# A change to a kernel

A Trainium2 kernel in raw Bass for eight cores. Each change is traced through the code before it is run; then its result is given, and at the end why.

## The inputs

From the reference program:

~~~python
kernel_name = 'mk_seq_postln_d1_jaxref_2048_d8f579'
~~~

The reference program's inputs, by name, type and shape, before any split over the cores:

~~~text
L0_attn_x: float32 [2, 4096, 2048]
L0_attn_wq_down: float32 [1536, 2048]
L0_attn_wq_up: float32 [2048, 1536]
L0_attn_wq_rope: float32 [1024, 1536]
L0_attn_q_norm_w: float32 [1536]
L0_attn_wkv_down: float32 [512, 2048]
L0_attn_kv_norm_w: float32 [512]
L0_attn_wkv_up: float32 [4096, 512]
L0_attn_wk_rope: float32 [64, 2048]
L0_attn_wo: float32 [2048, 2048]
L0_ffn_router_weight: float32 [8, 2048]
L0_ffn_sh_gate: float32 [8192, 2048]
L0_ffn_sh_up: float32 [8192, 2048]
L0_ffn_sh_down: float32 [2048, 8192]
L0_ffn_r_gate: float32 [1024, 2048]
L0_ffn_r_up: float32 [1024, 2048]
L0_ffn_r_down: float32 [2048, 1024]
~~~

## The kernel

This version passes the check below. Parts that the changes do not touch are left out, as marked.

~~~python
import numpy as np
from contextlib import ExitStack
import concourse.bass as bass
import concourse.mybir as mybir
from concourse.bass_utils import run_bass_kernel_spmd
F32 = mybir.dt.float32
BF16 = mybir.dt.bfloat16
I32 = mybir.dt.int32
AX = mybir.AxisListType.X
AF = mybir.ActivationFunctionType
ALU = mybir.AluOpType
NH, DN, DR, DV = 16, 128, 64, 128
QR, KVR, D = 1536, 512, 2048
S = 4096
TOK = 1024
EPS_RMS, EPS_LN = 1e-6, 1e-5
PI = float(np.pi)
LN1E4 = float(np.log(10000.0))
NDC = D // 128
NRC = QR // 128
NKC = KVR // 128
NGI = 72
NGR = NGI // 8
NT = TOK // 128
NG = 20
SCALE = float(1.0 / np.sqrt(DN + DR))
class Step:
    def __init__(self, eng, h):
        self.eng, self.h, self.n = eng, h, 0
    def done(self, inst):
        inst.then_inc(self.h, 1)
        self.n += 1
        self.eng.wait_ge(self.h, self.n)
def sincos_steps(vec, step, red, shifted, k_int, k_f, sin_dst, cos_dst, s_red):
    for dst, off in ((sin_dst, 0.0), (cos_dst, PI / 2)):
        step.done(vec.tensor_scalar(shifted, red, off, 0.0, ALU.add, ALU.add))
        step.done(vec.tensor_scalar(k_f, shifted, PI, 1.0 / (2 * PI),
                                    ALU.add, ALU.mult))
        step.done(vec.tensor_copy(k_int, k_f))
        step.done(vec.tensor_copy(k_f, k_int))
        step.done(vec.tensor_scalar(k_f, k_f, 2 * PI, 0.0, ALU.mult, ALU.add))
        step.done(vec.tensor_tensor(dst, shifted, k_f, ALU.subtract))
        step.done(vec.tensor_scalar(k_f, dst, PI, 2 * PI, ALU.is_gt, ALU.mult))
        step.done(vec.tensor_tensor(dst, dst, k_f, ALU.subtract))
        step.done(vec.tensor_scalar(k_f, dst, -PI, 2 * PI, ALU.is_lt, ALU.mult))
        vec.tensor_tensor(dst, dst, k_f, ALU.add).then_inc(s_red, 1)
def build_nc():
    nc = bass.Bass("TRN2", target_bir_lowering=False)
    ten, vec, sca, gps, syn = nc.tensor, nc.vector, nc.scalar, nc.gpsimd, nc.sync
    def din(name, shape):
        return nc.dram_tensor(name, shape, F32, kind="ExternalInput").ap()
    xo = din("xo", [8, 128, NDC * 128])
    xzh = din("xz", [24, 128, NDC * 128])
# ... lines 54 to 68 left out
    posk = din("posk", [128, 32])
    pos = din("pos", [1, TOK])
    out_ = nc.dram_tensor("out", [TOK, D], F32, kind="ExternalOutput").ap()
    qspn = nc.dram_tensor("qspn", [NH, 128, TOK], BF16, kind="Internal").ap()
    qspp = nc.dram_tensor("qspp", [NH, DR, TOK], BF16, kind="Internal").ap()
    wku_r = wku.rearrange("(c p) o -> p c o", p=128)
    st = ExitStack()
    with st:
        def sem(name):
            return st.enter_context(nc.semaphore(name))
        def sb(name, shape, dt, stack=st):
            return stack.enter_context(nc.sbuf_tensor(name, shape, dt))
        def ps(name, shape, stack=st):
            return stack.enter_context(nc.psum_tensor(name, shape, F32))
# ... lines 83 to 88 left out
        iota_t = sb("iota_t", [128, 128], F32)
        ident = sb("ident", [128, 128], BF16)
        s_const = sem("s_const")
        s_iota = sem("s_iota")
        s_freq = sem("s_freq")
        s_ident = sem("s_ident")
        s_stage = sem("s_stage")
        n_stage = [0]
        def stage_end():
            vec.tensor_copy(bar_s[:, 0:1], bar_s[:, 1:2]).then_inc(s_stage, 1)
            sca.activation(bar_s[:, 2:3], bar_s[:, 1:2], AF.Copy).then_inc(s_stage, 1)
            for e in (ten, gps, syn):
                e.nop().then_inc(s_stage, 1)
            n_stage[0] += 5
            for e in (ten, vec, sca, gps, syn):
                e.wait_ge(s_stage, n_stage[0])
        OH = sb("OH", [128, NH * TOK], BF16)
        W = sb("W", [128, 32768], BF16)
# ... lines 107 to 111 left out
        def sbA(name, shape, dt):
            return sb(name, shape, dt, stA)
        cost = sbA("cost", [128, TOK], F32)
        sint = sbA("sint", [128, TOK], F32)
        rsb = sbA("rsb", [128, TOK], F32)
        qpe = [sbA("qpe_e", [128, TOK], F32), sbA("qpe_o", [128, TOK], F32)]
        tC = sbA("tC", [128, TOK], F32)
        tD = sbA("tD", [128, TOK], I32)
# ... lines 120 to 123 left out
        post_sb = sbA("post_sb", [128, 32], F32)
# ... lines 125 to 145 left out
        wkg0 = W[:, 20480:21504]
        xo4 = OH[:].rearrange("p (t c k) -> p t c k", t=8, c=NDC)
        pkv = [ps(f"pkvA{i}", [128, 1024], stA) for i in range(2)]
        ptr = [ps(f"ptrA{i}", [128, 512], stA) for i in range(2)]
        pss = [ps(f"pssA{i}", [128, 512], stA) for i in range(2)]
        p_small = sem("p_small")
        p_ifr = sem("p_ifr")
        p_if = sem("p_if")
        p_step = sem("p_step")
        p_trd = sem("p_trd")
        p_sin = sem("p_sin")
        p_krm = sem("p_krm")
        p_xo = [sem(f"p_xo{i}") for i in range(8)]
# ... lines 159 to 182 left out
        a_qu = sem("a_qu")
        a_qe = sem("a_qe")
        a_spn = [sem(f"a_spn{i}") for i in range(4)]
        def qbank(g):
            return pkv[g // 2 % 2][:, (g % 2) * 512:(g % 2) * 512 + 512]
        def a_sp():
            syn.dma_start(post_sb[:], posk).then_inc(p_small, 16)
            syn.dma_start(qnw_sb[:], qnw).then_inc(p_small, 16)
            syn.dma_start(knb[:], knw.partition_broadcast(128)).then_inc(p_small, 16)
            syn.dma_start(rsb[:], pos.partition_broadcast(128)).then_inc(p_small, 16)
            syn.wait_ge(s_freq, 4)
            for q in range(4):
                syn.dma_start(ifq128[32 * q:32 * q + 32, 0:1], ifq[:]).then_inc(p_if, 16)
            for g4 in range(4):
                syn.wait_ge(a_rp, g4 + 1)
                for hh in range(4):
                    for half in range(2):
                        syn.dma_start(qspp[4 * g4 + hh][32 * half:32 * half + 32, :],
                                      rpb[half][32 * hh:32 * hh + 32, :]
                                      ).then_inc(a_spp, 16)
            for h in range(NH):
                for tt in range(2):
                    g = 2 * h + tt
                    syn.wait_ge(a_qe, g + 1)
                    syn.dma_start(qspn[h, :, tt * 512:(tt + 1) * 512],
                                  stg_n[g % 4][:]).then_inc(a_spn[g % 4], 16)
            syn.wait_ge(a_spp, 16 * 32)
            for i in range(4):
                syn.wait_ge(a_spn[i], 16 * 2 * NH // 4)
        def a_pool():
            gps.iota(ifr[:], [[1, 32]], channel_multiplier=0,
                     allow_small_or_imprecise_dtypes=True).then_inc(s_iota, 1)
            gps.iota(ifq[:], [[0, 1]], channel_multiplier=1,
                     allow_small_or_imprecise_dtypes=True).then_inc(s_iota, 1)
            def load_own(t):
                gps.dma_start(OH[:, t * 2048:t * 2048 + 2048], xo[t]).then_inc(p_xo[t], 16)
            def load_wu(h):
                if h >= 4:
                    gps.wait_ge(a_qu, 2 * (h - 4) + 2)
                gps.dma_start(wu_sl[h % 4], wqu[h]).then_inc(p_wu[h % 4], 16)
            def load_wr(g4):
                if g4 >= 2:
                    gps.wait_ge(a_ru, 2 * (g4 - 2) + 2)
                gps.dma_start(wr_sl[g4 % 2], wqr[g4]).then_inc(p_wr[g4 % 2], 16)
            load_own(0)
            for q in range(4):
                gps.dma_start(wkv[:, q * 2304:q * 2304 + 2304],
                              wkvh[q]).then_inc(p_wkv[q], 16)
            gps.iota(iota_t[:], [[1, 128]], channel_multiplier=-1,
                     allow_small_or_imprecise_dtypes=True).then_inc(s_iota, 1)
            gps.memset(ones_b[:], 1.0).then_inc(s_const, 1)
            gps.memset(bar_s[:], 0.0).then_inc(s_const, 1)
            gps.memset(epsk[:], EPS_RMS).then_inc(s_const, 1)
            gps.memset(epsq[:], EPS_RMS / SCALE ** 2).then_inc(s_const, 1)
            for b in range(8):
                if b:
# ... lines 239 to 261 left out
        def a_pe():
            ten.wait_ge(s_const, 4)
            ten.wait_ge(s_ident, 1)
            def latents(c):
                b, i = c // 4, c % 4
# ... lines 267 to 284 left out
                mm.then_inc(p_mm, 1)
            def turn(c):
                ten.wait_ge(p_nrm, c + 1)
                if c >= 2:
                    ten.wait_ge(p_te, c - 1)
                dst = ptr[c % 2][:].bitcast(BF16)
                for rc in range(NKC):
                    ten.transpose(dst[:, rc * 128:rc * 128 + 128],
                                  kvn[c % 2][:, rc * 128:rc * 128 + 128], ident[:])
                ten.transpose(dst[0:64, 512:640], krn[c % 2][:], ident[:]
                              ).then_inc(p_tr, 1)
# ... lines 296 to 343 left out
            ten.matmul(pss[1][:], ones_b[:], sqb[1][:], start=False,
                       stop=True).then_inc(a_ss, 1)
            for r in range(8):
                g4, half = r // 2, r % 2
# ... lines 348 to 374 left out
        def a_act():
            def turned(c):
                sca.wait_ge(p_tr, c + 1)
                sca.activation(
                    kvc_bf[:].rearrange("p (r s) -> p r s", r=NKC)[:, :, c * 128:c * 128 + 128],
                    ptr[c % 2][:].bitcast(BF16)[:, 0:512].rearrange("p (r k) -> p r k", r=NKC),
                    AF.Copy)
                sca.activation(kr_bf[0:64, c * 128:c * 128 + 128],
                               ptr[c % 2][:].bitcast(BF16)[0:64, 512:640],
                               AF.Copy).then_inc(p_te, 1)
            def sines(n):
                for k, dst in enumerate((sint, cost)):
                    sca.wait_ge(p_trd, 2 * n + k + 1)
                    sca.activation(dst[:], dst[:], AF.Sin).then_inc(p_sin, 1)
            sca.wait_ge(s_freq, 3)
            sca.activation(ifq[:], ifa[:], AF.Exp).then_inc(s_freq, 1)
            sca.wait_ge(p_ifr, 3)
            sca.activation(ifr[:], ifra[:], AF.Exp).then_inc(p_ifr, 1)
            sines(0)
            sca.wait_ge(s_const, 4)
            for c in range(32):
                kv2 = pkv[c % 2][:].rearrange("p (a k) -> p a k", a=2)[:, :, 0:256]
                sca.wait_ge(p_kr, c + 1)
                sca.activation(sqk[:].rearrange("p (a k) -> p a k", a=2), kv2, AF.Square,
                               accum_out=ssk[:, c:c + 1]).then_inc(p_sq, 1)
                sca.wait_ge(p_sq, c + 1)
                sca.activation(sdk[:, c:c + 1], ssk[:, c:c + 1], AF.Sqrt, bias=epsk[:],
                               scale=1.0 / KVR).then_inc(p_rt, 1)
                if c:
                    turned(c - 1)
            turned(31)
            sca.wait_ge(p_small, 64)
            for g in range(2 * NRC):
                rc, tt = g // 2, g % 2
                sca.wait_ge(a_mm, g + 1)
                o = rc * TOK + tt * 512
                sca.activation(qc_bf[:, o:o + 512], qbank(g), AF.Copy,
                               scale=qnw_sb[:, rc:rc + 1])
                if g >= 2:
                    sca.wait_ge(a_ss, g - 1)
                sca.activation(sqb[g % 2][:], qbank(g), AF.Square).then_inc(a_ev, 1)
                if g == 18:
                    sines(1)
            for tt in range(2):
                sca.wait_ge(a_ss, 2 * NRC - 1 + tt)
                sca.activation(rsb[:, tt * 512:tt * 512 + 512], pss[tt][:], AF.Sqrt,
                               bias=epsq[:],
                               scale=1.0 / QR / SCALE ** 2).then_inc(a_rt, 1)
            for r in range(8):
                sca.wait_ge(a_ru, r + 1)
                if r >= 2:
                    sca.wait_ge(a_rp, r // 2)
                sca.activation(qpe[r % 2][:], pkv[r % 2][:], AF.Copy).then_inc(a_re, 1)
                if r == 1:
                    for k in range(16):
                        sca.wait_ge(p_bld, k + 1)
                        o = k % 8 * 512
                        sca.activation((V0 if k >= 8 else K0)[:, o:o + 512], ptr[k % 2][:],
                                       AF.Copy).then_inc(p_ble, 1)
        def a_dve():
            step = Step(vec, p_step)
            c_hi = float(np.float32(LN1E4 / 32.0))
            def tables():
                sincos_steps(vec, step, qpe[0][:], qpe[1][:], tD[:], tC[:],
                             sint[:], cost[:], p_trd)
            vec.wait_ge(s_iota, 2)
            for src, fa, fb, done in ((ifq, ifa, ifb, s_freq), (ifr, ifra, ifrb, p_ifr)):
                vec.tensor_scalar(fa[:], src[:], -c_hi, 0.0, ALU.mult,
                                  ALU.add).then_inc(done, 1)
                vec.tensor_scalar(fb[:], src[:], c_hi - LN1E4 / 32.0, 0.0, ALU.mult,
                                  ALU.add).then_inc(done, 1)
                vec.wait_ge(done, 2)
                vec.tensor_tensor(fa[:], fa[:], fb[:], ALU.add).then_inc(done, 1)
            vec.wait_ge(p_small, 64)
            vec.wait_ge(p_ifr, 4)
            step.done(vec.tensor_tensor(
                qpe[0][:].rearrange("p (c f) -> p c f", f=32),
                post_sb[:].unsqueeze(2).to_broadcast([128, 32, 32]),
                ifr[:].unsqueeze(1).to_broadcast([128, 32, 32]), ALU.mult))
            tables()
            vec.wait_ge(s_iota, 3)
            vec.tensor_scalar(ident[:], iota_t[:], 0.0, 1.0, ALU.is_equal,
                              ALU.mult).then_inc(s_ident, 1)
            vec.wait_ge(p_sin, 2)
            for c in range(32):
                kv3 = pkv[c % 2][:].rearrange("p (a k) -> p a k", a=2)
                k2 = kv3[:, :, 256:288]
                f = slice(c * 32, c * 32 + 32)
                vec.wait_ge(p_mm, c + 1)
                if c >= 2:
                    vec.wait_ge(p_tr, c - 1)
                vec.tensor_tensor(kct[:].rearrange("p (a k) -> p a k", a=2), k2,
                                  cost[:, f].unsqueeze(1).to_broadcast([128, 2, 32]),
                                  ALU.mult)
                vec.tensor_tensor(
                    kst[:].rearrange("p (a k) -> p a k", a=2), k2,
                    sint[:, f].unsqueeze(1).to_broadcast([128, 2, 32]),
                    ALU.mult).then_inc(p_kr, 1)
                vec.wait_ge(p_kr, c + 1)
# ... lines 474 to 477 left out
                vec.wait_ge(p_rt, c + 1)
                step.done(vec.reciprocal(rsk[:, c:c + 1], sdk[:, c:c + 1]))
                vec.scalar_tensor_tensor(
                    kvn[c % 2][:].rearrange("p (a k) -> p a k", a=2), kv3[:, :, 0:256],
                    rsk[:, c:c + 1], knb[:].rearrange("p (a k) -> p a k", a=2),
                    ALU.mult, ALU.mult).then_inc(p_nrm, 1)
            vec.wait_ge(p_if, 64)
            step.done(vec.tensor_scalar(qpe[0][:], rsb[:], ifq128[:, 0:1], 0.0, ALU.mult,
                                        ALU.add))
            tables()
            for tt in range(2):
                vec.wait_ge(a_rt, tt + 1)
                r = rsb[:, tt * 512:tt * 512 + 512]
                vec.reciprocal(r, r).then_inc(a_rs, 1)
            vec.wait_ge(a_rs, 2)
            vec.wait_ge(p_sin, 4)
            vec.tensor_tensor(cost[:], cost[:], rsb[:], ALU.mult)
            step.done(vec.tensor_tensor(sint[:], sint[:], rsb[:], ALU.mult))
            rt1, rt2 = tC[:, 0:512], tC[:, 512:1024]
            for g4 in range(4):
                vec.wait_ge(a_re, 2 * g4 + 2)
                if g4:
                    vec.wait_ge(a_spp, 16 * 8 * g4)
                for bk in range(2):
                    c = slice(bk * 512, bk * 512 + 512)
                    vec.tensor_tensor(rt1, qpe[0][:, c], cost[:, c], ALU.mult)
                    step.done(vec.tensor_tensor(rt2, qpe[1][:, c], sint[:, c], ALU.mult))
                    step.done(vec.tensor_tensor(rpb[0][:, c], rt1, rt2, ALU.subtract))
                    vec.tensor_tensor(rt1, qpe[0][:, c], sint[:, c], ALU.mult)
                    step.done(vec.tensor_tensor(rt2, qpe[1][:, c], cost[:, c], ALU.mult))
                    last = vec.tensor_tensor(rpb[1][:, c], rt1, rt2, ALU.add)
                    if bk == 0:
# ... lines 510 to 524 left out
        def sbC(name, shape, dt):
            return sb(name, shape, dt, stC)
        KT = [K0] + [sbC(f"KT{i}", [128, S], BF16) for i in range(2)]
        VK = [V0] + [sbC(f"VK{i}", [128, S], BF16) for i in range(2)]
        wkg = [sbC(f"wkgC{i}", [128, NKC * 256], BF16) for i in range(2)]
        def buf(h):
            return 1 + h % 2 if h else 0
        qn_sl = [sbC(f"qnC{i}", [128, TOK], BF16) for i in range(2)]
        qp_sl = [sbC(f"qpC{i}", [128, TOK], BF16) for i in range(2)]
        P = [sbC(f"P{i}", [128, 1024], BF16) for i in range(3)]
# ... lines 535 to 568 left out
        for h in range(NH):
            for t in range(8, 0, -1):
                G = (t + 1) // 2
                for g in range(G):
                    groups.append((h, t, g, G, min(1024, t * 512 - g * 1024), 8 * h + 8 - t))
        NGRP = len(groups)
        def col(n):
            return (groups[n][0] % 2) * NG + n % NG
        def tile_cols(n):
            c = col(n)
            return slice(c - groups[n][3] + 1, c + 1)
        def ends_tile(n):
            return 0 <= n < NGRP and groups[n][2] == groups[n][3] - 1
        def side_job(n):
            if n >= NGRP:
                return None
            h, k = n // NG, n % NG
            if k < 16 and h + 1 < NH:
                return (h + 1, k)
            if k == 16 and h >= 1:
                return (h - 1, 16)
            return None
# ... lines 591 to 595 left out
        def c_sp():
            def load_q(h):
                if h >= 2:
                    syn.wait_ge(c_s, NG * (h - 1))
                syn.dma_start(qn_sl[h % 2][:], qspn[h]).then_inc(c_qn[h % 2], 16)
                syn.dma_start(qp_sl[h % 2][0:64, :], qspp[h]).then_inc(c_qp[h % 2], 16)
            for h in range(NH):
                load_q(h)
        def c_pool():
            def load_wkg(h):
                if h >= 3:
                    gps.wait_ge(c_b, side_no[h - 2, 15] + 1)
                gps.dma_start(wkg[h % 2][:].rearrange("p (c o) -> p c o", c=NKC),
                              wku_r[:, :, h * 256:(h + 1) * 256]
                              ).then_inc(c_wkg[h % 2], 16)
# ... lines 611 to 621 left out
        def c_pe():
            def build(h, k, dst):
                w = wkg[h % 2]
                ten.wait_ge(c_wkg[h % 2], 16 * ((h + 1) // 2))
# ... lines 626 to 663 left out
            def side(n):
                if side_job(n) is None:
                    return
                h, k = side_job(n)
                m = side_no[h, k]
                if m:
                    ten.wait_ge(c_be, m)
                mm = turn_outputs(h) if k == 16 else build(h, k, pB[:])
                mm.then_inc(c_b, 1)
            def turn_outputs(h):
                for i in range(2):
                    ten.wait_ge(c_on[i], 4 * (h + 1))
                for i in range(8):
                    mm = ten.transpose(pB[:].bitcast(BF16)[:, i * 128:i * 128 + 128],
                                       on[h % 2][:, i * 128:i * 128 + 128], ident[:])
                return mm
            def turn(n):
                width = groups[n][4]
                ten.wait_ge(c_exp, n + 1)
                if n:
                    ten.wait_ge(c_te, n)
                for b in range(width // 128):
                    mm = ten.transpose(pT[:].bitcast(BF16)[:, b * 128:b * 128 + 128],
                                       P[n % 3][:, b * 128:b * 128 + 128], ident[:])
                mm.then_inc(c_t, 1)
# ... lines 689 to 715 left out
        def c_act():
            def side_copy(m_key):
                h, k = m_key
                m = side_no[m_key]
                sca.wait_ge(c_b, m + 1)
                if k < 8:
                    dst, src = KT[buf(h)][:, k * 512:k * 512 + 512], pB[:]
                elif k < 16:
                    dst, src = VK[buf(h)][:, (k - 8) * 512:(k - 8) * 512 + 512], pB[:]
                else:
                    dst, src = OH[:, h * TOK:(h + 1) * TOK], pB[:].bitcast(BF16)
                sca.activation(dst, src, AF.Copy).then_inc(c_be, 1)
            n_wgt = 0
            for n in range(NGRP + 3):
                if side_job(n):
                    side_copy(side_job(n))
                if n < NGRP:
# ... lines 733 to 738 left out
                    if ends_tile(n) and G > 1:
                        n_wgt += 1
                        sca.wait_ge(c_top, n_wgt)
                        sca.activation(fac[:, tile_cols(n)], nmx[:, tile_cols(n)], AF.Exp,
                                       bias=top[:, tile % 16:tile % 16 + 1],
                                       scale=-1.0).then_inc(c_wgt, 1)
                if ends_tile(n - 3):
                    h, t, g, G, width, tile = groups[n - 3]
# ... lines 747 to 749 left out
                    if G > 1:
                        sca.activation(acc[tile % 2][:], pO[tile % 2][:, 0:128], AF.Copy,
                                       scale=fac[:, c:c + 1]).then_inc(c_o1, 1)
                    else:
                        sca.activation(on[h % 2][:, (t - 1) * 128:t * 128],
                                       pO[tile % 2][:, 0:128], AF.Copy,
                                       scale=fac[:, c:c + 1]).then_inc(c_on[tile % 2], 1)
            side_copy((NH - 1, 16))
        def c_dve():
# ... lines 759 to 761 left out
            for n in range(NGRP + 3):
                if n < NGRP:
# ... lines 764 to 766 left out
                    vec.tensor_reduce(nmx[:, c:c + 1], pS[n % 2][:, 0:width], AX, ALU.max,
                                      negate=True).then_inc(c_max, 1)
                    if ends_tile(n) and G > 1:
                        vec.wait_ge(c_max, n + 1)
                        vec.tensor_reduce(top[:, tile % 16:tile % 16 + 1],
                                          nmx[:, tile_cols(n)], AX,
                                          ALU.min).then_inc(c_top, 1)
                if 0 <= n - 2 < NGRP:
                    width = groups[n - 2][4]
# ... lines 776 to 778 left out
                if ends_tile(n - 1):
# ... lines 780 to 791 left out
                    else:
                        vec.wait_ge(c_exp, n)
                        vec.reciprocal(fac[:, cc], ssum[:, cc]).then_inc(c_fac, 1)
                if ends_tile(n - 3) and groups[n - 3][3] > 1:
                    h, t, g, G, width, tile = groups[n - 3]
# ... lines 797 to 813 left out
        xs = sb("xs", [128, NT * D], F32)
# ... lines 815 to 818 left out
        mv = sb("mv", [128, NT * 2], F32)
        sdv = sb("sdv", [128, NT], F32)
        rst = sb("rst", [128, NT], F32)
        nmr = sb("nmr", [128, NT], F32)
        lg = sb("lg", [128, NT * 8], F32)
        lgh = sb("lgh", [128, NT * 8], F32)
        tmk = sb("tmk", [128, NT * 8], F32)
        m1 = sb("m1", [128, NT], F32)
        m2 = sb("m2", [128, NT], F32)
        cmb = sb("cmb", [128, NT], F32)
        rwt = [stg[i][:].bitcast(F32) for i in range(2)]
        pg = [ps(f"pg{i}", [128, 512]) for i in range(2)]
        pu = [ps(f"pu{i}", [128, 512]) for i in range(2)]
        pd4 = ps("pd4", [128, 2048])
        x1T3 = x1T[:].rearrange("p (c t) -> p c t", c=NDC)
        t_xs = [sem(f"t_xs{i}") for i in range(NT)]
        t_wom = sem("t_wom")
        t_res = sem("t_res")
        t_st = sem("t_st")
        t_sd = sem("t_sd")
        t_rt = sem("t_rt")
        t_stg = sem("t_stg")
        t_tr = sem("t_tr")
        t_xt = sem("t_xt")
        t_x1 = sem("t_x1")
        t_gu = [sem(f"t_gu{i}") for i in range(4)]
        t_wd = [sem(f"t_wd{i}") for i in range(4)]
# ... lines 846 to 849 left out
        t_h = sem("t_h")
        t_lg = sem("t_lg")
        t_step = sem("t_step")
        t_m2 = sem("t_m2")
        t_e2 = sem("t_e2")
        t_cmb = sem("t_cmb")
        t_dm = sem("t_dm")
        t_acc = sem("t_acc")
        t_y = sem("t_y")
        t_out = sem("t_out")
        steps = [(0, 0), (1, 0), (0, 1), (1, 1)]
        steps += [(gi, tt) for gi in range(2, NGI) for tt in range(2)]
        step_no = {s: n for n, s in enumerate(steps)}
        N_LG = 128
        logits_after = []
        left = N_LG
        for gi, tt in steps:
            k = left if (gi, tt) == (15, 1) else min(left, 5 - tt) if gi >= 2 else 0
            logits_after.append(k)
            left -= k
        def down_after(gi, tt):
            if (gi, tt) == (15, 1):
                return 0
            return gi // 8 - 1 if tt == 1 and gi >= 16 and gi % 8 == 0 else None
        def down_blocks(g):
            if g < NGR - 1:
                return [(db, i) for db in range(4) for i in range(NT)]
            return [(db, i) for i in range(NT) for db in range(4)]
        def down_no(g, db, i):
            return 32 * g + (db * NT + i if g < NGR - 1 else 4 * i + db)
        def pd(n):
            return pd4[:, (n % 4) * 512:(n % 4) * 512 + 512]
        def gu(gi):
            return W[:, (gi % 4) * 4096:(gi % 4 + 1) * 4096]
        def wd(u):
            return W[:, (4 + u % 4) * 4096:(5 + u % 4) * 4096]
        def xtile(i, a=0, b=D):
            return xs[:, i * D + a:i * D + b]
        def t_sp():
# ... lines 889 to 891 left out
            for r in range(16):
                e, half = r // 2, r % 2
                if r < 2:
                    syn.wait_ge(t_tr, 2 * NT)
                else:
                    syn.wait_ge(t_lg, 8 * (r - 2) + 8)
                syn.dma_start(
                    rwt[half],
                    rw[e:e + 1, half * 1024:half * 1024 + 1024].partition_broadcast(128)
                ).then_inc(t_rw[half], 16)
            for i in range(NT):
                syn.wait_ge(t_y, i + 1)
                syn.dma_start(out_[i * 128:(i + 1) * 128, :],
                              xtile(i)).then_inc(t_out, 16)
            syn.wait_ge(t_out, 16 * NT)
        def t_pool():
            def load_gu(gi):
                gps.dma_start(gu(gi), wgu[gi]).then_inc(t_gu[gi % 4], 16)
            def load_wd(u):
                gps.dma_start(wd(u), wdn[u]).then_inc(t_wd[u % 4], 16)
# ... lines 912 to 926 left out
        def t_pe():
            def turn(i):
                ten.wait_ge(t_stg, i + 1)
                for p in range(2):
                    if i:
                        ten.wait_ge(t_xt, 2 * i + p - 1)
                    for c in range(8):
                        o = (8 * p + c) * 128
                        mm = ten.transpose(pg[p][:].bitcast(BF16)[:, c * 128:c * 128 + 128],
                                           stg[i % 2][:, o:o + 128], ident[:])
                    mm.then_inc(t_tr, 1)
            for db in range(4):
                ten.wait_ge(t_wo[db], 16)
                for i in range(NT):
                    n = db * NT + i
# ... lines 942 to 945 left out
                            pd(n), OH[:, h * TOK + i * 128:h * TOK + i * 128 + 128],
                            W[:, db * 8192 + h * 512:db * 8192 + h * 512 + 512],
                            start=(h == 0), stop=(h == NH - 1))
                    mm.then_inc(t_wom, 1)
                    if db == 3 and i >= 2:
                        turn(i - 2)
            turn(NT - 2)
            turn(NT - 1)
            def gate_up(gi, tt):
                n = step_no[gi, tt]
                w = n % 2
                ten.wait_ge(t_gu[gi % 4], 16 * (gi // 4 + 1))
                if n < 4:
                    ten.wait_ge(t_xt, 2 * NT)
                for half, bank in enumerate((pg[w], pu[w])):
                    if n >= 2:
                        ten.wait_ge(t_h if half else t_silu, n - 1)
                    for dc in range(NDC):
                        o = half * 2048 + dc * 128
                        mm = ten.matmul(
                            bank[:], gu(gi)[:, o:o + 128],
                            x1T[:, dc * TOK + tt * 512:dc * TOK + tt * 512 + 512],
                            start=(dc == 0), stop=(dc == NDC - 1))
                    mm.then_inc(t_up if half else t_gate, 1)
            def down(g):
                for db, i in down_blocks(g):
                    n = down_no(g, db, i)
                    u = 4 * g + db
                    ten.wait_ge(t_wd[u % 4], 16 * (u // 4 + 1))
                    ten.wait_ge(t_h, step_no[8 * g + 7, i // 4] + 1)
                    if n >= 4:
                        ten.wait_ge(t_acc, n - 3)
                    else:
                        ten.wait_ge(t_cmb, 1)
                    for ic in range(8):
                        o = (g % 2) * 8192 + ic * TOK + i * 128
                        mm = ten.matmul(pd(n), OH[:, o:o + 128],
                                        wd(u)[:, ic * 512:ic * 512 + 512],
                                        start=(ic == 0), stop=(ic == 7))
                    mm.then_inc(t_dm, 1)
            for gi, tt in steps:
                gate_up(gi, tt)
                g = down_after(gi, tt)
# ... lines 989 to 991 left out
        def t_act():
            def turned(i):
                for p in range(2):
                    sca.wait_ge(t_tr, 2 * i + p + 1)
                    sca.activation(
                        x1T3[:, 8 * p:8 * p + 8, i * 128:(i + 1) * 128],
                        pg[p][:].bitcast(BF16).rearrange("p (c t) -> p c t", c=8),
                        AF.Copy).then_inc(t_xt, 1)
            for i in range(NT):
                if i >= 3:
                    turned(i - 3)
                sca.wait_ge(t_st, i + 1)
                sca.activation(sdv[:, i:i + 1], sdv[:, i:i + 1],
                               AF.Sqrt).then_inc(t_sd, 1)
                sca.wait_ge(t_stg, i + 1)
                sca.activation(xtile(i), xtile(i), AF.Identity, bias=nmr[:, i:i + 1],
                               scale=rst[:, i:i + 1]).then_inc(t_x1, 1)
            for i in range(NT - 3, NT):
                turned(i)
            for n, (gi, tt) in enumerate(steps):
                sca.wait_ge(t_gate, n + 1)
                if n >= 2:
                    sca.wait_ge(t_h, n - 1)
                sca.activation(gs[n % 2][:], pg[n % 2][:], AF.Silu).then_inc(t_silu, 1)
                if (gi, tt) == (15, 1):
                    sca.wait_ge(t_m2, 1)
                    sca.activation(m2[:], m2[:], AF.Exp).then_inc(t_e2, 1)
            for i in range(NT):
                sca.wait_ge(t_st, NT + i + 1)
                sca.activation(sdv[:, i:i + 1], sdv[:, i:i + 1],
                               AF.Sqrt).then_inc(t_sd, 1)
                sca.wait_ge(t_rt, NT + i + 1)
                sca.activation(xtile(i), xtile(i), AF.Identity, bias=nmr[:, i:i + 1],
                               scale=rst[:, i:i + 1]).then_inc(t_y, 1)
        def t_dve():
            step = Step(vec, t_step)
            def row_norm(i, k):
                step.done(vec.bn_aggr(mv[:, 2 * i:2 * i + 2],
                                      stats[:, i * 24:i * 24 + 24]))
                vec.tensor_scalar(sdv[:, i:i + 1], mv[:, 2 * i + 1:2 * i + 2], 1.0,
                                  EPS_LN, ALU.mult, ALU.add).then_inc(t_st, 1)
                vec.wait_ge(t_sd, NT * k + i + 1)
                step.done(vec.reciprocal(rst[:, i:i + 1], sdv[:, i:i + 1]))
                vec.tensor_scalar(nmr[:, i:i + 1], mv[:, 2 * i:2 * i + 1],
                                  rst[:, i:i + 1], -1.0, ALU.mult,
                                  ALU.mult).then_inc(t_rt, 1)
            for db in range(4):
                for i in range(NT):
# ... lines 1040 to 1048 left out
                    if db == 3:
                        row_norm(i, 0)
                        vec.wait_ge(t_rt, i + 1)
                        if i >= 2:
                            vec.wait_ge(t_tr, 2 * i - 2)
                        vec.tensor_scalar(stg[i % 2][:], xtile(i),
                                          mv[:, 2 * i:2 * i + 1], rst[:, i:i + 1],
                                          ALU.subtract, ALU.mult).then_inc(t_stg, 1)
            def logits_part(n):
                r, i = n // 8, n % 8
                e, half = r // 2, r % 2
                q = i * 8 + e
                vec.wait_ge(t_rw[half], 16 * (r // 2 + 1))
                if n < NT:
                    vec.wait_ge(t_x1, i + 1)
                if n >= 2:
                    vec.wait_ge(t_lg, n - 1)
                o = (n % 2) * 1024
                vec.scalar_tensor_tensor(
                    pd4[:, o:o + 1024], xtile(i, half * 1024, half * 1024 + 1024), 1.0,
                    rwt[half], ALU.mult, ALU.mult,
                    accum_out=(lg if half else lgh)[:, q:q + 1]).then_inc(t_lg, 1)
            def weights_of_routed():
                l3 = lg[:].rearrange("p (i e) -> p i e", e=8)
                t3 = tmk[:].rearrange("p (i e) -> p i e", e=8)
                vec.wait_ge(t_lg, N_LG)
                step.done(vec.tensor_tensor(lg[:], lg[:], lgh[:], ALU.add))
                step.done(vec.reduce_max(m1[:], l3, axis=AX))
                step.done(vec.tensor_tensor(t3, l3, m1[:].unsqueeze(2).to_broadcast(
                    [128, NT, 8]), ALU.subtract))
                step.done(vec.tensor_scalar(lgh[:], tmk[:], 0.0, -1e30, ALU.is_ge,
                                            ALU.mult))
                step.done(vec.tensor_tensor(tmk[:], tmk[:], lgh[:], ALU.add))
                vec.reduce_max(m2[:], t3, axis=AX).then_inc(t_m2, 1)
                vec.wait_ge(t_e2, 1)
                step.done(vec.tensor_scalar(m1[:], m2[:], 1.0, 0.0, ALU.add, ALU.add))
                step.done(vec.reciprocal(m1[:], m1[:]))
                step.done(vec.tensor_tensor(m2[:], m2[:], m1[:], ALU.mult))
                vec.tensor_tensor(cmb[:], m1[:], m2[:], ALU.add).then_inc(t_cmb, 1)
            def down(g):
                for db, i in down_blocks(g):
                    n = down_no(g, db, i)
                    vec.wait_ge(t_dm, n + 1)
                    xd = xtile(i, db * 512, db * 512 + 512)
                    if g < NGR - 1:
                        vec.tensor_tensor(xd, xd, pd(n), ALU.add).then_inc(t_acc, 1)
                        continue
                    vec.wait_ge(t_cmb, 1)
                    vec.scalar_tensor_tensor(xd, pd(n), cmb[:, i:i + 1], xd, ALU.mult,
                                             ALU.add).then_inc(t_acc, 1)
                    vec.wait_ge(t_acc, n + 1)
                    step.done(vec.bn_stats(
                        stats[:, i * 24 + db * 6:i * 24 + db * 6 + 6], xd))
                    if db == 3:
                        row_norm(i, 1)
            n_lg = 0
            for n, (gi, tt) in enumerate(steps):
# ... lines 1106 to 1109 left out
                o = (gi // 8 % 2) * 8192 + (gi % 8) * TOK + tt * 512
                vec.tensor_tensor(OH[:, o:o + 512], gs[n % 2][:], pu[n % 2][:],
                                  ALU.mult).then_inc(t_h, 1)
                for _ in range(logits_after[n]):
                    logits_part(n_lg)
                    n_lg += 1
                if (gi, tt) == (15, 1):
                    weights_of_routed()
                g = down_after(gi, tt)
                if g is not None:
                    down(g)
            down(NGR - 1)
        for part in (t_sp, t_pool, t_pe, t_act, t_dve):
            part()
    return nc
def _qrope_perm():
    idx = []
    for g4 in range(4):
        for h in range(4 * g4, 4 * g4 + 4):
            idx.append(h * 64 + np.arange(0, 64, 2))
        for h in range(4 * g4, 4 * g4 + 4):
            idx.append(h * 64 + np.arange(1, 64, 2))
    return np.concatenate(idx)
def _gate_up(gate, up):
    def blocks(w):
        n = w.shape[0] // 128
        return w.reshape(n, 128, NDC, 128).transpose(0, 3, 2, 1)
    return np.stack([blocks(gate), blocks(up)], axis=2)
def _slabs(w, n):
    c, o = w.shape
    return np.ascontiguousarray(
        w.reshape(c // 128, 128, o // n, n).transpose(2, 1, 0, 3)).reshape(o // n, 128, -1)
def _chunks(x):
    n, d = x.shape
    return np.ascontiguousarray(
        x.reshape(n // 128, 128, d // 128, 128).transpose(0, 3, 2, 1)
    ).reshape(n // 128, 128, -1)
def kernel(**inp):
    f32 = lambda k: np.asarray(inp["L0_" + k], dtype=np.float32)
    x = np.ascontiguousarray(f32("attn_x"))
    T = lambda a: np.ascontiguousarray(a.T)
# ... lines 1151 to 1174 left out
    for core in range(8):
        b, j = core // 4, core % 4
        chunks = [4 * (t - 1) + j for t in range(1, 9)]
        cols = np.concatenate([np.arange(c * 128, c * 128 + 128) for c in chunks])
# ... lines 1179 to 1203 left out
    for core in range(8):
        b, cols = cols_l[core]
# ... lines 1206 to 1208 left out
~~~

## The check

Each version is built for the chip and then run in the instruction-level simulator with its race detector on. The run must end, and the outputs must be finite and agree with the reference within bounds. A version can fail by a data race, a semaphore race, a deadlock, NaN or inf, wrong values, a read of memory that it has not written, or a refusal by the build. The simulator fills memory that was never written with NaN and refuses most reads of bytes that still belong to an earlier tile.

## Change 1, to the kernel above

~~~diff
--- before.py
+++ after.py
@@ -34,16 +34,26 @@
 def sincos_steps(vec, step, red, shifted, k_int, k_f, sin_dst, cos_dst, s_red):
     for dst, off in ((sin_dst, 0.0), (cos_dst, PI / 2)):
         step.done(vec.tensor_scalar(shifted, red, off, 0.0, ALU.add, ALU.add))
+        yield
         step.done(vec.tensor_scalar(k_f, shifted, PI, 1.0 / (2 * PI),
                                     ALU.add, ALU.mult))
+        yield
         step.done(vec.tensor_copy(k_int, k_f))
+        yield
         step.done(vec.tensor_copy(k_f, k_int))
+        yield
         step.done(vec.tensor_scalar(k_f, k_f, 2 * PI, 0.0, ALU.mult, ALU.add))
+        yield
         step.done(vec.tensor_tensor(dst, shifted, k_f, ALU.subtract))
+        yield
         step.done(vec.tensor_scalar(k_f, dst, PI, 2 * PI, ALU.is_gt, ALU.mult))
+        yield
         step.done(vec.tensor_tensor(dst, dst, k_f, ALU.subtract))
+        yield
         step.done(vec.tensor_scalar(k_f, dst, -PI, 2 * PI, ALU.is_lt, ALU.mult))
+        yield
         vec.tensor_tensor(dst, dst, k_f, ALU.add).then_inc(s_red, 1)
+        yield
 def build_nc():
     nc = bass.Bass("TRN2", target_bir_lowering=False)
     ten, vec, sca, gps, syn = nc.tensor, nc.vector, nc.scalar, nc.gpsimd, nc.sync
@@ -149,6 +159,7 @@
         ptr = [ps(f"ptrA{i}", [128, 512], stA) for i in range(2)]
         pss = [ps(f"pssA{i}", [128, 512], stA) for i in range(2)]
         p_small = sem("p_small")
+        p_post = sem("p_post")
         p_ifr = sem("p_ifr")
         p_if = sem("p_if")
         p_step = sem("p_step")
@@ -186,7 +197,7 @@
         def qbank(g):
             return pkv[g // 2 % 2][:, (g % 2) * 512:(g % 2) * 512 + 512]
         def a_sp():
-            syn.dma_start(post_sb[:], posk).then_inc(p_small, 16)
+            syn.dma_start(post_sb[:], posk).then_inc(p_post, 16)
             syn.dma_start(qnw_sb[:], qnw).then_inc(p_small, 16)
             syn.dma_start(knb[:], knw.partition_broadcast(128)).then_inc(p_small, 16)
             syn.dma_start(rsb[:], pos.partition_broadcast(128)).then_inc(p_small, 16)
@@ -214,6 +225,8 @@
                      allow_small_or_imprecise_dtypes=True).then_inc(s_iota, 1)
             gps.iota(ifq[:], [[0, 1]], channel_multiplier=1,
                      allow_small_or_imprecise_dtypes=True).then_inc(s_iota, 1)
+            gps.iota(iota_t[:], [[1, 128]], channel_multiplier=-1,
+                     allow_small_or_imprecise_dtypes=True).then_inc(s_iota, 1)
             def load_own(t):
                 gps.dma_start(OH[:, t * 2048:t * 2048 + 2048], xo[t]).then_inc(p_xo[t], 16)
             def load_wu(h):
@@ -228,8 +241,6 @@
             for q in range(4):
                 gps.dma_start(wkv[:, q * 2304:q * 2304 + 2304],
                               wkvh[q]).then_inc(p_wkv[q], 16)
-            gps.iota(iota_t[:], [[1, 128]], channel_multiplier=-1,
-                     allow_small_or_imprecise_dtypes=True).then_inc(s_iota, 1)
             gps.memset(ones_b[:], 1.0).then_inc(s_const, 1)
             gps.memset(bar_s[:], 0.0).then_inc(s_const, 1)
             gps.memset(epsk[:], EPS_RMS).then_inc(s_const, 1)
@@ -382,15 +393,15 @@
                 sca.activation(kr_bf[0:64, c * 128:c * 128 + 128],
                                ptr[c % 2][:].bitcast(BF16)[0:64, 512:640],
                                AF.Copy).then_inc(p_te, 1)
-            def sines(n):
+            def sines(n, cols):
                 for k, dst in enumerate((sint, cost)):
                     sca.wait_ge(p_trd, 2 * n + k + 1)
-                    sca.activation(dst[:], dst[:], AF.Sin).then_inc(p_sin, 1)
+                    sca.activation(dst[:, cols], dst[:, cols], AF.Sin).then_inc(p_sin, 1)
             sca.wait_ge(s_freq, 3)
             sca.activation(ifq[:], ifa[:], AF.Exp).then_inc(s_freq, 1)
             sca.wait_ge(p_ifr, 3)
             sca.activation(ifr[:], ifra[:], AF.Exp).then_inc(p_ifr, 1)
-            sines(0)
+            sines(0, slice(0, 512))
             sca.wait_ge(s_const, 4)
             for c in range(32):
                 kv2 = pkv[c % 2][:].rearrange("p (a k) -> p a k", a=2)[:, :, 0:256]
@@ -402,8 +413,10 @@
                                scale=1.0 / KVR).then_inc(p_rt, 1)
                 if c:
                     turned(c - 1)
+                if c == 12:
+                    sines(1, slice(512, 1024))
             turned(31)
-            sca.wait_ge(p_small, 64)
+            sca.wait_ge(p_small, 48)
             for g in range(2 * NRC):
                 rc, tt = g // 2, g % 2
                 sca.wait_ge(a_mm, g + 1)
@@ -414,7 +427,7 @@
                     sca.wait_ge(a_ss, g - 1)
                 sca.activation(sqb[g % 2][:], qbank(g), AF.Square).then_inc(a_ev, 1)
                 if g == 18:
-                    sines(1)
+                    sines(2, slice(0, 1024))
             for tt in range(2):
                 sca.wait_ge(a_ss, 2 * NRC - 1 + tt)
                 sca.activation(rsb[:, tt * 512:tt * 512 + 512], pss[tt][:], AF.Sqrt,
@@ -434,10 +447,12 @@
         def a_dve():
             step = Step(vec, p_step)
             c_hi = float(np.float32(LN1E4 / 32.0))
-            def tables():
-                sincos_steps(vec, step, qpe[0][:], qpe[1][:], tD[:], tC[:],
-                             sint[:], cost[:], p_trd)
-            vec.wait_ge(s_iota, 2)
+            def tables(cc):
+                return sincos_steps(vec, step, qpe[0][:, cc], qpe[1][:, cc], tD[:, cc],
+                                    tC[:, cc], sint[:, cc], cost[:, cc], p_trd)
+            vec.wait_ge(s_iota, 3)
+            vec.tensor_scalar(ident[:], iota_t[:], 0.0, 1.0, ALU.is_equal,
+                              ALU.mult).then_inc(s_ident, 1)
             for src, fa, fb, done in ((ifq, ifa, ifb, s_freq), (ifr, ifra, ifrb, p_ifr)):
                 vec.tensor_scalar(fa[:], src[:], -c_hi, 0.0, ALU.mult,
                                   ALU.add).then_inc(done, 1)
@@ -445,16 +460,16 @@
                                   ALU.add).then_inc(done, 1)
                 vec.wait_ge(done, 2)
                 vec.tensor_tensor(fa[:], fa[:], fb[:], ALU.add).then_inc(done, 1)
-            vec.wait_ge(p_small, 64)
+            vec.wait_ge(p_post, 16)
             vec.wait_ge(p_ifr, 4)
             step.done(vec.tensor_tensor(
                 qpe[0][:].rearrange("p (c f) -> p c f", f=32),
                 post_sb[:].unsqueeze(2).to_broadcast([128, 32, 32]),
                 ifr[:].unsqueeze(1).to_broadcast([128, 32, 32]), ALU.mult))
-            tables()
-            vec.wait_ge(s_iota, 3)
-            vec.tensor_scalar(ident[:], iota_t[:], 0.0, 1.0, ALU.is_equal,
-                              ALU.mult).then_inc(s_ident, 1)
+            for _ in tables(slice(0, 512)):
+                pass
+            second = tables(slice(512, 1024))
+            vec.wait_ge(p_small, 48)
             vec.wait_ge(p_sin, 2)
             for c in range(32):
                 kv3 = pkv[c % 2][:].rearrange("p (a k) -> p a k", a=2)
@@ -481,16 +496,22 @@
                     kvn[c % 2][:].rearrange("p (a k) -> p a k", a=2), kv3[:, :, 0:256],
                     rsk[:, c:c + 1], knb[:].rearrange("p (a k) -> p a k", a=2),
                     ALU.mult, ALU.mult).then_inc(p_nrm, 1)
+                if 1 <= c <= 10:
+                    next(second)
+                    next(second)
+                if c == 15:
+                    vec.wait_ge(p_sin, 4)
             vec.wait_ge(p_if, 64)
             step.done(vec.tensor_scalar(qpe[0][:], rsb[:], ifq128[:, 0:1], 0.0, ALU.mult,
                                         ALU.add))
-            tables()
+            for _ in tables(slice(0, 1024)):
+                pass
             for tt in range(2):
                 vec.wait_ge(a_rt, tt + 1)
                 r = rsb[:, tt * 512:tt * 512 + 512]
                 vec.reciprocal(r, r).then_inc(a_rs, 1)
             vec.wait_ge(a_rs, 2)
-            vec.wait_ge(p_sin, 4)
+            vec.wait_ge(p_sin, 6)
             vec.tensor_tensor(cost[:], cost[:], rsb[:], ALU.mult)
             step.done(vec.tensor_tensor(sint[:], sint[:], rsb[:], ALU.mult))
             rt1, rt2 = tC[:, 0:512], tC[:, 512:1024]
@@ -831,6 +852,8 @@
         pu = [ps(f"pu{i}", [128, 512]) for i in range(2)]
         pd4 = ps("pd4", [128, 2048])
         x1T3 = x1T[:].rearrange("p (c t) -> p c t", c=NDC)
+        jk = sb("jk", [128, 1024], BF16)
+        pt2 = [pg[1], pu[1]]
         t_xs = [sem(f"t_xs{i}") for i in range(NT)]
         t_wom = sem("t_wom")
         t_res = sem("t_res")
@@ -861,10 +884,11 @@
         steps += [(gi, tt) for gi in range(2, NGI) for tt in range(2)]
         step_no = {s: n for n, s in enumerate(steps)}
         N_LG = 128
+        ROUTED = (44, 1)
         logits_after = []
         left = N_LG
-        for gi, tt in steps:
-            k = left if (gi, tt) == (15, 1) else min(left, 5 - tt) if gi >= 2 else 0
+        for n in range(len(steps)):
+            k = min(left, 2) if n >= 10 else 0
             logits_after.append(k)
             left -= k
         def down_after(gi, tt):
@@ -932,7 +956,7 @@
                         ten.wait_ge(t_xt, 2 * i + p - 1)
                     for c in range(8):
                         o = (8 * p + c) * 128
-                        mm = ten.transpose(pg[p][:].bitcast(BF16)[:, c * 128:c * 128 + 128],
+                        mm = ten.transpose(pt2[p][:].bitcast(BF16)[:, c * 128:c * 128 + 128],
                                            stg[i % 2][:, o:o + 128], ident[:])
                     mm.then_inc(t_tr, 1)
             for db in range(4):
@@ -949,14 +973,12 @@
                     mm.then_inc(t_wom, 1)
                     if db == 3 and i >= 2:
                         turn(i - 2)
-            turn(NT - 2)
-            turn(NT - 1)
             def gate_up(gi, tt):
                 n = step_no[gi, tt]
                 w = n % 2
                 ten.wait_ge(t_gu[gi % 4], 16 * (gi // 4 + 1))
-                if n < 4:
-                    ten.wait_ge(t_xt, 2 * NT)
+                if n < 2:
+                    ten.wait_ge(t_xt, NT if n == 0 else 2 * NT)
                 for half, bank in enumerate((pg[w], pu[w])):
                     if n >= 2:
                         ten.wait_ge(t_h if half else t_silu, n - 1)
@@ -967,6 +989,8 @@
                             x1T[:, dc * TOK + tt * 512:dc * TOK + tt * 512 + 512],
                             start=(dc == 0), stop=(dc == NDC - 1))
                     mm.then_inc(t_up if half else t_gate, 1)
+                    if n == 0:
+                        turn(NT - 2 + half)
             def down(g):
                 for db, i in down_blocks(g):
                     n = down_no(g, db, i)
@@ -975,8 +999,6 @@
                     ten.wait_ge(t_h, step_no[8 * g + 7, i // 4] + 1)
                     if n >= 4:
                         ten.wait_ge(t_acc, n - 3)
-                    else:
-                        ten.wait_ge(t_cmb, 1)
                     for ic in range(8):
                         o = (g % 2) * 8192 + ic * TOK + i * 128
                         mm = ten.matmul(pd(n), OH[:, o:o + 128],
@@ -995,25 +1017,27 @@
                     sca.wait_ge(t_tr, 2 * i + p + 1)
                     sca.activation(
                         x1T3[:, 8 * p:8 * p + 8, i * 128:(i + 1) * 128],
-                        pg[p][:].bitcast(BF16).rearrange("p (c t) -> p c t", c=8),
+                        pt2[p][:].bitcast(BF16).rearrange("p (c t) -> p c t", c=8),
                         AF.Copy).then_inc(t_xt, 1)
             for i in range(NT):
-                if i >= 3:
-                    turned(i - 3)
                 sca.wait_ge(t_st, i + 1)
                 sca.activation(sdv[:, i:i + 1], sdv[:, i:i + 1],
                                AF.Sqrt).then_inc(t_sd, 1)
-                sca.wait_ge(t_stg, i + 1)
-                sca.activation(xtile(i), xtile(i), AF.Identity, bias=nmr[:, i:i + 1],
-                               scale=rst[:, i:i + 1]).then_inc(t_x1, 1)
-            for i in range(NT - 3, NT):
+                if i >= 2:
+                    turned(i - 2)
+            for i in range(NT - 2, NT):
                 turned(i)
             for n, (gi, tt) in enumerate(steps):
                 sca.wait_ge(t_gate, n + 1)
                 if n >= 2:
                     sca.wait_ge(t_h, n - 1)
                 sca.activation(gs[n % 2][:], pg[n % 2][:], AF.Silu).then_inc(t_silu, 1)
-                if (gi, tt) == (15, 1):
+                if n < NT:
+                    sca.wait_ge(t_rt, n + 1)
+                    sca.wait_ge(t_stg, n + 1)
+                    sca.activation(xtile(n), xtile(n), AF.Identity, bias=nmr[:, n:n + 1],
+                                   scale=rst[:, n:n + 1]).then_inc(t_x1, 1)
+                if (gi, tt) == ROUTED:
                     sca.wait_ge(t_m2, 1)
                     sca.activation(m2[:], m2[:], AF.Exp).then_inc(t_e2, 1)
             for i in range(NT):
@@ -1061,11 +1085,10 @@
                 vec.wait_ge(t_rw[half], 16 * (r // 2 + 1))
                 if n < NT:
                     vec.wait_ge(t_x1, i + 1)
-                if n >= 2:
-                    vec.wait_ge(t_lg, n - 1)
-                o = (n % 2) * 1024
+                if n:
+                    vec.wait_ge(t_lg, n)
                 vec.scalar_tensor_tensor(
-                    pd4[:, o:o + 1024], xtile(i, half * 1024, half * 1024 + 1024), 1.0,
+                    jk[:], xtile(i, half * 1024, half * 1024 + 1024), 1.0,
                     rwt[half], ALU.mult, ALU.mult,
                     accum_out=(lg if half else lgh)[:, q:q + 1]).then_inc(t_lg, 1)
             def weights_of_routed():
@@ -1113,7 +1136,7 @@
                 for _ in range(logits_after[n]):
                     logits_part(n_lg)
                     n_lg += 1
-                if (gi, tt) == (15, 1):
+                if (gi, tt) == ROUTED:
                     weights_of_routed()
                 g = down_after(gi, tt)
                 if g is not None:
~~~

### Trace

1. Hunks in order.
- `sincos_steps` becomes a generator of 20 yields.
- `p_post` takes over the `post_sb` load; `p_small` falls to three DMAs.
- The `iota_t` iota moves ahead of the Pool loads.
- `sines(n, cols)` runs three times, so `p_sin` ends at 6 and `p_trd` at 6. The call at `c == 12` is new.
- DVE builds `ident` first, the tables for columns 0:512 next, and 512:1024 inside the c loop.
- The tail adds `jk` (2 KiB) and `pt2 = [pg[1], pu[1]]`.
- Logits become two per step from step 10, and `ROUTED = (44, 1)`.
- The last two `turn` calls go inside `gate_up` step 0, and the `t_xt` waits change.
- PE `down` loses its `t_cmb` wait.
- The ACT normalisation of `xtile` moves into the step loop.
- `logits_part` writes `jk` under `t_lg >= n`.

2. Load counts. `p_small` gets 16 each from `qnw_sb`, `knb` and `rsb`, and both waits are 48. `p_post` gets 16 before `post_sb` is read. `s_iota` gets three Pool increments and the only printed wait is 3, which covers `ifr`, `ifq` and `iota_t`. No partial count is used, so this closes.

3. Does the generator finish before its consumers? `next(second)` twice for c = 1..10 makes 20 calls, hence 20 instructions. Instruction 10 raises `p_trd` to 3 at c = 5, and instruction 20 raises it to 4 at c = 10. ACT at c = 12 waits for 3 and 4. DVE reaches c = 10 needing from ACT no count later than `p_rt` 11, so there is no cycle. DVE at the end of c = 15 waits `p_sin` 4; c = 16 is the first to read column 512. The third table raises `p_trd` to 5 and 6, which `sines(2, ...)` awaits, and `p_sin >= 6` precedes the product with `rsb`. In-place Sin on 0:512 is disjoint from the DVE writes at 512:1024. This closes.

4. Are the transposes safe in `pg[1]` and `pu[1]`? Step 0 has w = 0 and writes `pg[0]`, `pu[0]`, so `turn(6)` and `turn(7)` use other banks. Step 0 waits `t_xt >= 8`, meaning turns 0..3, exactly the tokens 0..511 of tt = 0. Step 1 uses `pg[1]`, `pu[1]` after `t_xt >= 16`, when every transpose has been evacuated. Inside `turn(6)` the waits are 11 and 12, matching the evacuations of turn 5. Step 2 follows on the same PE queue. No bank conflict appears.

5. Can the startup deadlock? ACT at i does Sqrt, then `turned(i-2)`. DVE row i = 7 needs `t_tr >= 12`, i.e. turn 5, which PE issues after output-projection row 7. `turn(6)` needs `t_stg` 7, and ACT runs `turned(6)` and `turned(7)` before the step loop. Of the turns, the gate half of PE step 0 needs only 0..3. There is no printed cycle.

6. The moved normalisation. ACT at steps 0..7 waits `t_rt n+1` and `t_stg n+1`, so the DVE read of `xtile(n)` for `stg` is over. Logit parts 0..7 run in steps 10..13 and wait `t_x1`. Later reads and `down` follow all eight waits. This closes.

7. The removed `t_cmb` wait. `pd4` no longer holds logits scratch. Its prior readers are DVE's projection evacuations, issued before any `t_h` increment. PE `down(0)` waits `t_h >= step_no[7, 0] + 1`, raised by later DVE work. This closes.

8. `jk`: `scalar_tensor_tensor` writes bf16 SBUF, with `accum_out` in fp32 `lg` or `lgh`. The wait `t_lg >= n` separates successive writes. The tail's total space cannot be formed because lines 815 to 818 are left out.

9. Delayed logits against `down`. Parts run from step 10, so step s does parts 2(s-10) and 2(s-10)+1, ending at step 73. The old schedule finished all 128 before `down(0)` at (15,1), which is step 31. Now `down(0)` updates `xtile` with `vec.tensor_tensor(xd, xd, pd(n), ALU.add).then_inc(t_acc, 1)` while logits remain. Does this spoil values? `m1` becomes 1/(1+e) and `m2` becomes e/(1+e), and `cmb` is their sum, 1 for any finite logits. The changed logits do not alter the result.

10. Is the read after those writes ordered? In `down(0)` the last four writes are n = 28..31: db = 3, i = 4..7, columns 1536..2047. DVE's last wait there is `t_dm >= 32`. PE issued matmul 31 after `t_acc >= 28`, which covers writes 0..27 only. Write 28 raises `t_acc` to 29, which nothing printed awaits at this point.

11. Step 32 runs parts 44 and 45. For part 44, r = 44 // 8 = 5, half = 1, i = 4: it reads `xtile(4, 1024, 2048)`. That overlaps write 28, `xtile(4, 1536, 2048)`. Its waits are `t_rw[1]` and `t_lg >= 44`. The 44th increment is part 43, issued in step 31 before `down(0)`. Hence `t_lg` says nothing about write 28.

12. Could step 32 supply the order indirectly? PE `gate_up(16, 0)` waits on `t_h` and `t_silu` at 31, both from step 30's work, and on the weight load. ACT's Silu waits `t_h` 31. The DVE lines 1106 to 1109 and the Pool waits are left out. A wait on this step's `t_up` or `t_silu` would bring no more than `t_acc >= 28`. The `t_h` product issued between is not itself awaited.

13. Does one DVE queue suffice? The Trainium skill's VectorE page states that the DRAIN does not make a same-engine read-after-write safe without a semaphore. It does measure that one intervening DVE op removes the staleness, so stale bytes on silicon are unlikely here. However, the accesses remain unordered by semaphore, and this kernel places a completion wait on its printed same-engine RAW pairs.

14. Other boundaries. Part 45 waits for part 44, a later DVE instruction than write 28. `down(1)` after step 33 is followed by part 48 (i = 0, half 0), `down(2)` after step 49 by part 80 (i = 0, half 0), and `down(3)` after step 65 by part 112 (i = 0, half 0). Their columns 0..1023 lie in writes already covered. Only part 44 is exposed.

15. Ranking: the missing order between write 28 of `down(0)` and logit part 44 is fixed by the static schedule, so it stands on every run. Space for `jk` is an open but weaker doubt. Counts, banks and final values close. The forecast is a data race on `xs`, tile 4, columns 1536..2047.

Verdict before the run: it fails with a data race (chance of passing: 23 in 100).

### Result

The version failed with a data race.

~~~text
RaceCondition: Single-core race (core 0)
READ(xs) without proper synchronization with prior op WRITE(xs) which is DVE instruction #1804, but this READ is only synchronized with DVE instructions through #1803.
Prior Instruction I-28943 : DVE TensorTensor out=[dt.float32@xs_set+9728:[[16384, 128], [1, 512]]] in=[dt.float32@xs_set+9728:[[16384, 128], [1, 512]], dt.float32@pd4_set:[[2048, 128], [1, 512]]] op=AluOpType.add  update:S[t_acc]++1
Current Instruction I-28956 : DVE TensorScalarPtr out=[dt.bfloat16@jk_set:[[1024, 128], [1, 1024]], dt.float32@lg_set+34:[[64, 128], [1, 1]]] in=[dt.float32@xs_set+9216:[[16384, 128], [1, 1024]], 1, dt.float32@stg1_set:[[1024, 128], [1, 1024]]] op0=AluOpType.mult reverse0=False op1=AluOpType.mult reverse1=False apply_transpose=False is_tensor_scalar_addr=False is_scalar_tensor_tensor=True is_tensor_tensor_scan=False negate_second_output=False  update:S[t_lg]++1
~~~

## Trying a fix

Step 11 found it. Offset 9728 is 4 * 2048 + 1536, write 28 of `down(0)`, DVE #1804; offset 9216 is part 44, `lg` column 34. The repair must await DVE's own last `t_acc` counts; a wait closing each non-final `down` covers every boundary.

~~~diff
--- before.py
+++ after.py
@@ -1125,4 +1125,6 @@
                     if db == 3:
                         row_norm(i, 1)
+                if g < NGR - 1:
+                    vec.wait_ge(t_acc, 32 * (g + 1))
             n_lg = 0
             for n, (gi, tt) in enumerate(steps):
~~~

The last block of a non-final `down(g)` has number 32 * g + 31, so `t_acc` reaches 32 * (g + 1) exactly there. DVE then holds part 44 until write 28 is complete. The increments come from DVE instructions issued before the wait, so no deadlock arises, and PE waits stay valid. The remaining risk is a second fault behind the first, in later steps or the moved routing at `ROUTED`; the printed counts there close. Chance of passing: 88 in 100.

The patched version passed the check.

The run confirms that part 44 is now ordered after write 28; it was not run on a chip. The patch adds more order than needed: by step 14 only the boundary after `down(0)` is exposed, yet DVE waits after all eight non-final `down` calls. "The repair must await DVE's own last `t_acc` counts" is too strong: count 29 suffices, and taking every logit before `down(0)` is another place to mend.

## Why change 1 failed

The detector wants a DVE read of bytes that an earlier DVE op wrote to follow a wait, direct or through another engine, that covers the completion of that write, or an explicit drain; queue order alone does not supply it. The message says that the waits before part 44 reach only DVE #1803, one short of add 28. In the earlier kernel all 128 parts were issued by step 31, before `down(0)`, so no logit read bytes that a `down` had updated.

On a chip, likely checker only: adds 29 to 31 and the `t_h` product intervene, and the VectorE page measured that one intervening DVE op removes the staleness. Also `cmb` sums to 1 for finite logits. Not run on a chip.

The trace in hindsight. The forecast was right, and steps 10 and 11 decided it. Step 14's other boundaries recount correctly. Steps 7, 8 and 12 leaned on left-out lines; the message settles step 12, since no left-out wait ordered add 28. Step 8's space doubt is settled: this version built and ran, and the patched version keeps `jk`. The patched version also lacks the PE `t_cmb` wait of step 7 and passes, which settles nothing about the chip. It still takes the later logits from updated `xtile` values and agrees with the reference, as step 9 argued. Step 13's mild view of silicon matches the VectorE page.

To carry over. When a read is rescheduled past in-place updates on the same engine, find the updates whose completion no earlier wait covers, here the last four because PE runs four banks ahead. For each one whose bytes a moved read touches, check that a wait before the read, direct or through another engine, covers a count raised by that update or by a later compute instruction of the same queue, or that an explicit drain stands between.
